# A change to a kernel

A Trainium2 kernel in raw Bass. Each change is traced through the code before it is run; then its result is given, and at the end why.

## The inputs

The reference program's inputs, by name, type and shape:

~~~text
x: float32 [512, 512]
src: int32 [16384]
dst: int32 [16384]
edge_attr_4: float32 [16384, 4]
edge_attr_8: float32 [16384, 8]
L0_gnn_W_q: float32 [512, 512]
L0_gnn_b_q: float32 [512]
L0_gnn_W_k: float32 [512, 512]
L0_gnn_b_k: float32 [512]
L0_gnn_W_v: float32 [512, 512]
L0_gnn_b_v: float32 [512]
L0_gnn_W_e: float32 [512, 512]
L0_gnn_b_e: float32 [512]
L0_gnn_W_o: float32 [512, 512]
L0_gnn_b_o: float32 [512]
L0_gnn_edge_emb: float32 [64]
L0_gnn_edge_attn: float32 [8, 64]
L0_gnn_ln_g: float32 [512]
L0_gnn_ln_b: float32 [512]
L0_mix_Wqkv: float32 [512, 1536]
L0_ffn_Wg: float32 [512, 8]
L0_ffn_bg: float32 [8]
L0_ffn_W1: float32 [8, 512, 1024]
L0_ffn_W3: float32 [8, 512, 1024]
L0_ffn_W2: float32 [8, 1024, 512]
L1_gnn_W: float32 [1024, 512]
L1_gnn_b: float32 [512]
L1_mix_W_qkv: float32 [512, 1536]
L1_mix_W_out: float32 [512, 512]
L1_mix_b_out: float32 [512]
L1_ffn_gate_w: float32 [8, 512]
L1_ffn_biases: float32 [8]
L1_ffn_w1: float32 [8, 512, 1024]
L1_ffn_w3: float32 [8, 512, 1024]
L1_ffn_w2: float32 [8, 1024, 512]
L1_ffn_sw1: float32 [512, 1024]
L1_ffn_sw3: float32 [512, 1024]
L1_ffn_sw2: float32 [1024, 512]
L2_gnn_Wq: float32 [512, 2048]
L2_gnn_bq: float32 [2048]
L2_gnn_Wk: float32 [512, 2048]
L2_gnn_bk: float32 [2048]
L2_gnn_Wv: float32 [512, 2048]
L2_gnn_bv: float32 [2048]
L2_gnn_Wskip: float32 [512, 2048]
L2_gnn_bskip: float32 [2048]
L2_gnn_Wlin: float32 [2048, 512]
L2_gnn_blin: float32 [512]
L2_gnn_gamma: float32 [512]
L2_gnn_beta: float32 [512]
L2_mix_qkv_w: float32 [1536, 512]
L2_mix_qkv_b: float32 [1536]
L2_mix_out_w: float32 [512, 512]
L2_mix_out_b: float32 [512]
L2_mix_ln_gamma: float32 [512]
L2_mix_ln_beta: float32 [512]
L2_ffn_w_gating: float32 [512, 16]
L2_ffn_w1: float32 [16, 512, 256]
L2_ffn_w2: float32 [16, 256, 512]
L3_gnn_W_up0: float32 [128, 128]
L3_gnn_W_up1: float32 [128, 128]
L3_gnn_W_mlp1: float32 [8, 64]
L3_gnn_W_mlp2: float32 [64, 64]
L3_gnn_W_mlp3: float32 [64, 64]
L3_gnn_W_mlp4: float32 [64, 512]
L3_gnn_W_out0: float32 [256, 128]
L3_gnn_W_out1: float32 [256, 128]
L3_mix_Wq: float32 [512, 512]
L3_mix_bq: float32 [512]
L3_mix_Wk: float32 [512, 512]
L3_mix_bk: float32 [512]
L3_mix_Wv: float32 [512, 512]
L3_mix_bv: float32 [512]
L3_mix_Wo: float32 [512, 512]
L3_mix_bo: float32 [512]
L3_mix_W1: float32 [512, 256]
L3_mix_b1: float32 [256]
L3_mix_W2: float32 [256, 512]
L3_mix_b2: float32 [512]
L3_mix_g1: float32 [512]
L3_mix_be1: float32 [512]
L3_mix_g2: float32 [512]
L3_mix_be2: float32 [512]
L3_ffn_input_patterns: float32 [256, 512]
L3_ffn_process_input_weights: float32 [1024, 256]
L3_ffn_process_values: float32 [1024, 256]
L3_ffn_output_input_weights: float32 [256, 256]
L3_ffn_output_patterns: float32 [256, 512]
~~~

## The kernel

This version passes the check below. Parts that the changes do not touch are left out, as marked.

~~~python
from contextlib import ExitStack
import numpy as np
import concourse.bass as bass
from concourse import mybir
P = 128
NODES = 512
DIM = 512
TILES = NODES // P
CHUNKS = DIM // P
EDGES = 16384
EDGE_TILES = EDGES // P
HEADS = 8
HEAD = DIM // HEADS
BANK = 512
SCRATCHES = 3
# ... lines 16 to 18 left out
F16 = mybir.dt.float16
I32 = mybir.dt.int32
# ... lines 21 to 27 left out
        self.engine, self.sem, self.count = engine, sem, 0
# ... lines 29 to 34 left out
        self.sem, self.value = sem, value
# ... lines 36 to 41 left out
        self.nc, self.stack = nc, stack
# ... lines 43 to 54 left out
    def sb(self, name, shape, dtype=F32):
        return self.stack.enter_context(self.nc.sbuf_tensor(name, shape, dtype))
# ... lines 57 to 65 left out
    def section(self, first, chunks=4, width=512):
        return self.wpool[:, first * 2048:first * 2048 + chunks * width].rearrange("p (c n) -> p c n", c=chunks)
    def bank(self, i):
        return self.psum[:, i, :]
class Stage:
    def __init__(self, core, name):
        self.core, self.name, self.sems = core, name, []
    def __enter__(self):
        core = self.core
# ... lines 75 to 79 left out
        self.block = self.opened.__enter__()
        return self
    def sem(self, name):
        s = self.core.nc.alloc_semaphore(name=f"{self.name}_{name}", num=self.numbers[len(self.sems)])
        self.sems.append(s)
        return s
# ... lines 86 to 89 left out
        self.core.used = [s.num for s in self.sems]
# ... lines 91 to 93 left out
def product(nc, core, out, pairs):
    n = len(pairs)
    for j, (left, right) in enumerate(pairs):
        if right is None:
            last = nc.tensor.transpose(out, left, core.ident[0:left.shape[0], 0:left.shape[0]])
        else:
            last = nc.tensor.matmul(out, left, right, start=(j == 0), stop=(j == n - 1))
    return last
def split_product(nc, out, pairs, start=True, stop=True):
    n = len(pairs)
    for j, ((left, left_low), (right, right_low)) in enumerate(pairs):
        nc.tensor.matmul(out, left, right, start=start and j == 0, stop=False)
        nc.tensor.matmul(out, left, right_low, start=False, stop=False)
        last = nc.tensor.matmul(out, left_low, right, start=False, stop=stop and j == n - 1)
    return last
class Tile:
    def __init__(self, parts, engine, loads=()):
        self.parts, self.engine, self.loads = parts, engine, loads
def products_stage(core, name, tiles, finish, issue=None, params=(), banks=8, ordered=False):
# ... lines 113 to 122 left out
            def _(sp):
                issue(sp)
        @st.block.tensor
        def _(pe):
            for t, tile in enumerate(tiles):
                for load in tile.loads:
                    load().wait(pe)
                if t >= banks:
                    pe.wait_ge(taken[tiles[t - banks].engine], place[t - banks] + 1)
                for rows, c0, c1, pairs in tile.parts:
                    last = product(nc, core, core.bank(t % banks)[0:rows, c0:c1], pairs)
                last.then_inc(filled, 1)
        if order["V"]:
            @st.block.vector
            def _(dve):
                for load in params:
                    load().wait(dve)
                for t in order["V"]:
                    dve.wait_ge(filled, t + 1)
                    if ordered and place[t] > 0:
                        dve.wait_ge(taken["V"], place[t])
                    finish(t, nc.vector, core.bank(t % banks), chain_v).then_inc(taken["V"], 1)
        if order["A"]:
            @st.block.scalar
            def _(act):
                for load in params:
                    load().wait(act)
                for t in order["A"]:
                    act.wait_ge(filled, t + 1)
                    finish(t, nc.scalar, core.bank(t % banks), chain_a).then_inc(taken["A"], 1)
def copy_out(nc, engine, out, in_):
    return nc.vector.tensor_copy(out, in_) if engine is nc.vector else nc.scalar.copy(out, in_)
def transpose_stage(core, name, dst, blocks):
    nc = core.nc
    tiles = [Tile([(P, i * P, (i + 1) * P, [(blocks(i, c), None)]) for i in range(TILES)], "VA"[c % 2])
             for c in range(CHUNKS)]
    products_stage(core, name, tiles, lambda t, e, ps, chain: copy_out(nc, e, dst[:, t, :], ps))
def rows_of(src):
    return lambda i, c: src[:, i, c * P:(c + 1) * P]
def norm_turn_stage(core, name, src, dst, dstT=None, scale=None, shift=None, add=None, issue=None, params=(), also=None):
    nc = core.nc
    stats, moments, deviation = core.stats, core.moments, core.deviation
    with Stage(core, name) as st:
        added, variance_ready, deviation_ready = st.sem("sum_ready"), st.sem("variance_ready"), st.sem("deviation_ready")
# ... lines 167 to 170 left out
            def _(sp):
                issue(sp)
        if add is not None:
            @st.block.gpsimd
            def _(pool):
                for i in range(TILES):
                    nc.gpsimd.tensor_tensor(src[:, i, :], src[:, i, :], add[:, i, :], ALU.add).then_inc(added, 1)
        @st.block.scalar
        def _(act):
            for i in range(TILES):
                act.wait_ge(variance_ready, i + 1)
                nc.scalar.activation(deviation[:, i, 1:2], deviation[:, i, 0:1], ACT.Sqrt).then_inc(deviation_ready, 1)
            for i in range(TILES if dstT is not None else 0):
                act.wait_ge(turned, i + 1)
                nc.scalar.copy(dstT[:, :, i * P:(i + 1) * P], core.bank(i).rearrange("p (c n) -> p c n", c=CHUNKS))
        @st.block.tensor
        def _(pe):
            for i in range(TILES if dstT is not None else 0):
                pe.wait_ge(normed, i + 1)
                product_of = [(core.bank(i)[:, c * P:(c + 1) * P], dst[:, i, c * P:(c + 1) * P]) for c in range(CHUNKS)]
                for out, block in product_of:
                    last = nc.tensor.transpose(out, block, core.ident[:])
                last.then_inc(turned, 1)
# ... lines 194 to 223 left out
def softmax_stage(core, name, units, width, scale=1.0, mask=None, weigh=None, normal=False, keep=None,
                  turned=None, values=None, per_value=1, finish=None, issue=None):
    nc = core.nc
    n, blocks = len(units), width // P
    scores, exps, sums, negmax = core.scores, core.exps, core.sums, core.negmax
# ... lines 229 to 238 left out
            def _(sp):
                issue(sp)
# ... lines 241 to 328 left out
        def _(sp):
            sp.dma_start(core.src_i[:], src_dram).then_inc(landed, 16)
            sp.dma_start(core.dst_i[:], dst_dram).then_inc(landed, 16)
            sp.dma_start(core.x[:], x_dram.rearrange("(i p) d -> p i d", p=P)).then_inc(x_landed, 16)
            sp.wait_ge(x_landed, 16)
        @st.block.gpsimd
        def _(pool):
            nc.gpsimd.memset(core.ident[:], 0.0).then_inc(made, 1)
            nc.gpsimd.memset(core.ones[:], 1.0)
            pool.wait_ge(made, 1)
            nc.gpsimd.affine_select(out=core.ident[:], in_=core.ident[:], compare_op=ALU.not_equal, fill=1.0, base=0,
                                    pattern=[[-1, P]], channel_multiplier=1)
            nc.gpsimd.iota(core.iota_i[:], [[1, NODES]], base=0, channel_multiplier=0).then_inc(made, 1)
        @st.block.vector
        def _(dve):
            dve.wait_ge(landed, 32)
            nc.vector.tensor_copy(core.src_f[:], core.src_i[:])
            nc.vector.tensor_copy(core.dst_f[:], core.dst_i[:])
            dve.wait_ge(made, 2)
            nc.vector.tensor_copy(core.iota[:], core.iota_i[:])
            nc.vector.tensor_copy(core.iota_half, core.iota_i[:])
# ... lines 350 to 390 left out
def weights(dram, cols=None):
    w = dram.rearrange("(c p) n -> p c n", p=P)
    return w if cols is None else w[:, :, cols[0]:cols[1]]
def linear_tiles(left, right, engines, loads=(), width=DIM):
# ... lines 395 to 397 left out
def turned_tiles(right, weight, engines, loads=(), first=0):
# ... lines 399 to 403 left out
    xn, xnT = core.xn, core.xnT
    with ExitStack() as local:
        core.open_pool(local, 11)
        def sb(name, shape, dtype=F32):
            return local.enter_context(nc.sbuf_tensor("g0_" + name, shape, dtype))
        part = [core.section(j) for j in range(11)]
        qT, kT, v, _, xe, mask = part[5:11]
        rows, cols = sb("rows", [P, 6, 512]), sb("cols", [P, 12])
# ... lines 412 to 454 left out
def store_stage(core, out_dram, src):
    nc = core.nc
    with Stage(core, "store") as st:
        stored = st.sem("output_stored")
        @st.block.sync
        def _(sp):
            sp.dma_start(out_dram.rearrange("(i p) d -> p i d", p=P), src[:]).then_inc(stored, 16)
            sp.wait_ge(stored, 16)
# ... lines 463 to 476 left out
        def bank(h):
            return core.bank(h).rearrange("p (c n) -> p c n", c=2)
        @st.block.gpsimd
        def _(pool):
            pool.wait_ge(tops_ready, 1)
            nc.gpsimd.partition_all_reduce(tops[:, 2:4], tops[:, 0:2], P, bass.bass_isa.ReduceOp.max).then_inc(tops_shared, 1)
# ... lines 483 to 560 left out
        def sb(name, shape, dtype=F32):
            return local.enter_context(nc.sbuf_tensor("m0_" + name, shape, dtype))
# ... lines 563 to 577 left out
            def _(sp):
                issue(sp)
# ... lines 580 to 586 left out
            def _(dve):
                for full, marks in ((qT, qlT), (kT, klT)):
                    pairs = full[:].rearrange("p c (n two) -> p c n two", two=2)
                    chain(nc.vector.tensor_tensor(marks[:], pairs[:, :, :, 0], pairs[:, :, :, 1], ALU.add))
                    chain(nc.vector.tensor_scalar(marks[:], marks[:], 0.5, None, ALU.mult))
# ... lines 592 to 633 left out
def linear_attention(core, name, q_turned, k_rows, v_rows, out, epsilon=0.0, factor=None):
# ... lines 635 to 637 left out
        def sb(n, shape):
            return local.enter_context(nc.sbuf_tensor(f"{name}_{n}", shape, F32))
# ... lines 640 to 666 left out
            def _(pe):
                for i in range(TILES):
                    rows = slice(i * P, (i + 1) * P)
                    for j in range(pairs):
                        last = product(nc, core, core.bank(2 * i)[:, j * P:(j + 1) * P], [(q_turned[:, j, rows], kv[:, j, :])])
                    for j in range(pairs if factor is None else 0):
                        last = product(nc, core, core.bank(2 * i + 1)[:, 2 * j:2 * j + 2], [(q_turned[:, j, rows], k_sum[:, j, :])])
                    last.then_inc(ready, 1)
# ... lines 675 to 690 left out
        def _(dve):
            for j, a in enumerate(x):
                nc.vector.tensor_scalar(scratch[j][:], a[:], 0.0, None, ALU.min).then_inc(clamped, 1)
            for j, a in enumerate(x):
                dve.wait_ge(exponed, j + 1)
                nc.vector.scalar_tensor_tensor(out=a[:], in0=a[:], scalar=0.0, in1=scratch[j][:], op0=ALU.max, op1=ALU.add)
        @st.block.scalar
        def _(act):
            for j in range(len(x)):
                act.wait_ge(clamped, j + 1)
                nc.scalar.activation(scratch[j][:], scratch[j][:], ACT.Exp).then_inc(exponed, 1)
# ... lines 702 to 707 left out
        rows = local.enter_context(nc.sbuf_tensor("m1_rows", [P, 1, 512], F32))
# ... lines 709 to 711 left out
            def _(sp):
                for j in range(3):
                    L[j] = core.load(sp, part[j], weights(w["m1_Wqkv"], (j * DIM, (j + 1) * DIM)))
                L[3] = core.load(sp, part[3], weights(w["m1_Wout"]))
                L["rows"] = core.load(sp, rows[:], w["m1_rows"].rearrange("(o r) n -> o r n", o=1).to_broadcast([P, 1, 512]))
# ... lines 717 to 733 left out
        rows = local.enter_context(nc.sbuf_tensor("m2_rows", [P, 5, 512], F32))
        cols = local.enter_context(nc.sbuf_tensor("m2_cols", [P, 4], F32))
# ... lines 736 to 764 left out
class Gate:
    def __init__(self, core, name, local, weight, bias, experts, columns, rule):
        def sb(n, shape, dtype=F32):
            return local.enter_context(core.nc.sbuf_tensor(f"{name}_{n}", shape, dtype))
        self.core, self.experts, self.rule, self.dram = core, experts, rule, (weight, bias)
        self.gate = sb("gate", [P, 4, columns])
        self.w_sb, self.b_sb = sb("weight", [P, 4, experts]), sb("bias", [P, experts])
        self.scores, self.biased = sb("scores", [P, 4, experts]), sb("biased", [P, 4, experts])
# ... lines 773 to 783 left out
        core, experts = self.core, self.experts
        self.bank = core.bank(bank)
# ... lines 786 to 797 left out
    def choose(self, dve):
        core, chain, gate, experts = self.core, self.chain, self.gate, self.experts
        nc = core.nc
        scores, biased, tops, tops_biased = self.scores, self.biased, self.tops, self.tops_biased
# ... lines 802 to 841 left out
def experts_stage(core, name, w1, w3, w2, gates, experts, raw, first_loads):
# ... lines 843 to 845 left out
    with ExitStack() as local, Stage(core, name) as st:
        def sb(n, shape, dtype=F32R):
            return local.enter_context(nc.sbuf_tensor(f"{name}_{n}", shape, dtype))
# ... lines 849 to 855 left out
        ready, silu_ready, h_ready = st.sem("products_ready"), st.sem("silu_ready"), st.sem("hidden_ready")
        h_rounded, h_split = st.sem("hidden_high_ready"), st.sem("hidden_split")
# ... lines 858 to 868 left out
        def piece_source(e, p):
            if p < 4:
                cols = slice((p // 2) * 512, (p // 2 + 1) * 512)
# ... lines 872 to 889 left out
        def _(pe):
            def one(e, b, last):
                for m in range(chunks):
                    if m >= 2:
                        pe.wait_ge(h_ready, chunks * e + m - 1)
                    for j in range(2):
# ... lines 896 to 899 left out
                        cols = slice((m % half) * P, (m % half + 1) * P)
# ... lines 901 to 966 left out
        def _(dve):
# ... lines 968 to 972 left out
            def one(e, b, last):
                for m in range(chunks):
# ... lines 975 to 978 left out
                    nc.vector.tensor_tensor(h_low[:, m, :], h[:, m % 2, :], h_high[:, m, :].bitcast(F32),
                                            ALU.subtract).then_inc(h_split, 1)
# ... lines 981 to 992 left out
            for c in range(CHUNKS):
                dve.wait_ge(x_rounded, c + 1)
                nc.vector.tensor_tensor(x_low[:, c, :], core.xnT[:, c, :], x_high[:, c, :].bitcast(F32),
                                        ALU.subtract).then_inc(x_split, 1)
# ... lines 997 to 999 left out
            over_experts(dve, one)
def layer0_ffn(core, w):
# ... lines 1002 to 1014 stand in the diff
L2_HIDDEN = 256
def capacity_gate_stage(core, weight, coefficient, place):
    nc = core.nc
    E = L2_EXPERTS
    with ExitStack() as local, Stage(core, "f2_gate") as st:
        def sb(n, shape, dtype=F32):
            return local.enter_context(nc.sbuf_tensor(f"f2g_{n}", shape, dtype))
        w_sb, raw, negmax, total = sb("weight", [P, 4, E]), sb("raw", [P, 4, E]), sb("negmax", [P, 4]), sb("total", [P, 4])
        tops, index, index_f = sb("tops", [P, 2, 4, 8]), sb("index", [P, 2, 4, 8], U32), sb("index_f", [P, 2, 4, 8])
        mask, position, kept = sb("mask", [P, 2, 4, E]), sb("position", [P, 2, 4, E]), sb("kept", [P, 2, 4, E])
        rest, share, before = sb("rest", [P, 4, E]), sb("share", [P, 2, 4]), sb("before", [P, P])
# ... lines 1026 to 1031 left out
        def _(sp):
            sp.dma_start(w_sb[:], weights(weight)).then_inc(landed, 16)
        @st.block.gpsimd
        def _(pool):
            nc.gpsimd.affine_select(out=before[:], in_=core.ones[:], compare_op=ALU.is_gt, fill=0.0, base=0,
                                    pattern=[[1, P]], channel_multiplier=-1).then_inc(before_ready, 1)
# ... lines 1038 to 1054 left out
        def _(act):
            act.wait_ge(maxima, 1)
            for i in range(TILES):
                last = nc.scalar.activation(raw[:, i, :], core.bank(0)[:, i * E:(i + 1) * E], ACT.Exp, bias=negmax[:, i:i + 1],
                                            accum_out=total[:, i:i + 1])
                last.then_inc(expd, 1)
# ... lines 1061 to 1101 left out
def layer2_ffn(core, w):
    nc = core.nc
    with ExitStack() as local:
        def sb(n, shape):
            return local.enter_context(nc.sbuf_tensor(f"f2_{n}", shape, F32))
# ... lines 1107 to 1113 left out
        W1 = [core.section(6 + b, 4, L2_HIDDEN) for b in range(2)]
        W2 = [core.section(8 + b, 2, DIM) for b in range(2)]
        pairs = L2_EXPERTS // 2
        L1, L2 = [], []
        def issue(sp):
# ... lines 1119 to 1125 stand in the diff
            combined, turned, entered = st.sem("combine_ready"), st.sem("combine_turned"), st.sem("inputs_ready")
            turn_copied, in_copied = st.sem("turned_copied"), st.sem("inputs_copied")
# ... lines 1128 to 1130 left out
            chained = st.sem("vector_chain")
            def load1(sp, e, b):
                sp.dma_start(W1[b], w["f2_W1"][bass.ds(e, 1)].rearrange("o (c p) n -> p (o c) n", p=P)).then_inc(landed1[b], 16)
            def load2(sp, e, b):
                sp.dma_start(W2[b], w["f2_W2"][bass.ds(e, 1)].rearrange("o (c p) n -> p (o c) n", p=P)).then_inc(landed2[b], 16)
            @st.block.sync
            def _(sp):
                with sp.Fori(1, pairs) as s:
                    for b in range(2):
                        sp.wait_ge(hid_ready, 2 * s + b - 1)
                        load1(sp, 2 * s + b, b)
                    for b in range(2):
                        sp.wait_ge(out_ready, 2 * s + b - 1)
                        load2(sp, 2 * s + b, b)
# ... lines 1145 to 1228 left out
def layer1_gnn(core, w):
    nc = core.nc
    with ExitStack() as local:
        core.open_pool(local, 3)
        sumT, W = core.section(0), core.section(1, 8, DIM)
        rows = local.enter_context(nc.sbuf_tensor("g1_rows", [P, 1, 512], F32))
# ... lines 1235 to 1263 left out
def layer2_gnn(core, w):
    nc = core.nc
    heads = 4
    with ExitStack() as local:
        core.open_pool(local, 12)
        def sb(name, shape):
            return local.enter_context(nc.sbuf_tensor("g2_" + name, shape, F32))
        rows, cols = sb("rows", [P, 7, 512]), sb("cols", [P, 48])
# ... lines 1272 to 1293 left out
        for n in range(heads):
# ... lines 1295 to 1301 left out
            products_stage(core, f"g2_qkv{n}",
                           turned_tiles(core.xnT, Wq, "A", [lambda: L["g2_Wq", n]]) + turned_tiles(core.xnT, Wk, "A", [lambda: L["g2_Wk", n]])
                           + linear_tiles(core.xnT, Wv, "V", [lambda: L["g2_Wv", n]]), finish,
                           params=[lambda: L["rows"], lambda: L["cols"]], issue=load_head(n, after_attention))
            softmax_stage(core, f"g2_attention{n}",
                          [[(qT[:, c, i * P:(i + 1) * P], kT[:, c, :]) for c in range(4)] for i in range(TILES)], NODES,
                          scale=DIM ** -0.5, mask=lambda u: mask[:, u, :], weigh=lambda u: core.edges_to[:, u, :],
# ... lines 1309 to 1324 left out
        norm_turn_stage(core, "g2_norm", v, core.branches, scale=rows[:, 5, :], shift=rows[:, 6, :])
MUL = 128
SILU_2MOM = 1.679177
GROUP = 4
BLOCKS = 8
def edges_stage(core, w, table, sums):
    nc = core.nc
    groups = EDGE_TILES // GROUP
    with ExitStack() as local, Stage(core, "g3_edges") as st:
# ... lines 1334 to 1342 stand in the diff
        raw = sb("messages", [P, 2, BLOCKS * MUL])
        high = [sb(f"messages_high_{b}", [P, GROUP, BLOCKS * MUL], F32R) for b in range(2)]
        low = [sb(f"messages_low_{b}", [P, GROUP, BLOCKS * MUL], F32R) for b in range(2)]
        hot = [sb(f"one_hots_{b}", [P, GROUP, NODES], F32R) for b in range(2)]
        params = st.sem("parameters_landed")
        feat_landed = [st.sem(f"features_landed_{b}") for b in range(2)]
        rows_landed = core.gather_sems
        attr_ready = st.sem("attributes_scaled")
        mlp_ready, mlp_made, tpw_ready = st.sem("mlp_products"), st.sem("mlp_silus"), st.sem("edge_weights_ready")
        t2_ready, vectors_ready, raw_ready = st.sem("w2_s0_ready"), st.sem("vector_a_ready"), st.sem("raw_messages_ready")
# ... lines 1353 to 1359 stand in the diff
        @st.block.sync
# ... lines 1361 to 1369 stand in the diff
                for b in range(2):
                    sp.wait_ge(mlp_ready, 3 * (2 * s + b) - 5)
                    features(2 * s + b, b)
        @st.block.gpsimd
        def _(pool):
            def gather(g, b, first):
                if not first:
                    pool.wait_ge(raw_ready, GROUP * g - GROUP)
                nc.gpsimd.tensor_copy(senders[:, b, :], core.src_i[:, bass.ds(GROUP * g, GROUP)])
                pool.drain()
                for j in range(GROUP):
# ... lines 1381 to 1408 stand in the diff
                    pe.wait_ge(message_ready, GROUP * g + GROUP)
                if half == 0 and not (first and r == 0):
                    pe.wait_ge(added, 4 * g + m + 1)
                out = core.bank(SUM_BANK if half == 0 else 4 + m)
                start, stop = (True, True) if half == 0 else (first, last)
                for j in range(GROUP):
                    for p, part in enumerate((high, low)):
                        done = nc.tensor.matmul(out, hot[b][:, j, m * P:(m + 1) * P],
                                                part[b][:, j, half * BANK:(half + 1) * BANK],
                                                start=start and j == 0 and p == 0, stop=stop and j == GROUP - 1 and p == 1,
# ... lines 1419 to 1424 left out
                    done.then_inc(group_read, 1)
            def group(g, b, use, sum_g, has_next=True, sum_first=False):
                def between(*products):
                    for r in products if sum_g is not None else ():
                        add_up(sum_g, r, 1 - b, first=sum_first)
                edge_weights(g, 2)
                between(0)
                edge_weights(g, 3)
                between(1)
                if has_next:
                    layer(g + 1, 1 - b, 0, use)
                between(2)
                if has_next:
                    layer(g + 1, 1 - b, 1, use)
                between(3, 4)
                if has_next:
                    layer(g + 1, 1 - b, 2, use)
                between(5)
                if has_next:
# ... lines 1444 to 1451 stand in the diff
            edge_weights(0, 1, first=True)
            group(0, 0, 1, None)
            group(1, 1, 2, 0, sum_first=True)
            with pe.Fori(1, groups // 2 - 1) as s:
                for b in range(2):
                    group(2 * s + b, b, s + 1 + b, 2 * s + b - 1)
            group(groups - 2, 0, groups // 2, groups - 3)
            group(groups - 1, 1, 0, groups - 2, has_next=False)
            for r in range(BLOCKS):
                add_up(groups - 1, r, 1, last=True)
        @st.block.scalar
        def _(act):
# ... lines 1464 to 1470 stand in the diff
                    last = nc.scalar.activation(raw[:, j % 2, (2 + 2 * m) * MUL:(3 + 2 * m) * MUL], t2[:, j % 2, :], ACT.Copy,
                                                scale=attr[:, bass.ds(4 * GROUP * g + 4 * j + m + 1, 1)])
                last.then_inc(vectors_ready, 1)
            def high_part(g, j, b, reused):
                if j == 0 and reused:
                    act.wait_ge(group_read, g - 1)
                act.wait_ge(vectors_ready, GROUP * g + j + 1)
                act.wait_ge(raw_ready, GROUP * g + j + 1)
                nc.scalar.copy(high[b][:, j, :], raw[:, j % 2, :]).then_inc(high_ready, 1)
            def group(g, b, reused=True, has_next=True):
                high_part(g, 0, b, reused)
                high_part(g, 1, b, reused)
                vectors(g, 2)
                high_part(g, 2, b, reused)
                if has_next:
                    hidden(g + 1, 0)
                vectors(g, 3)
                high_part(g, 3, b, reused)
                if has_next:
                    hidden(g + 1, 1)
                    hidden(g + 1, 2)
                    vectors(g + 1, 0)
                    vectors(g + 1, 1)
            act.wait_ge(attr_ready, 1)
            for n in range(3):
                hidden(0, n)
# ... lines 1497 to 1500 left out
            with act.Fori(1, groups // 2 - 1) as s:
# ... lines 1502 to 1506 left out
        def _(dve):
            def link(instruction, g, j, n):
                instruction.then_inc(chained, 1)
                dve.wait_ge(chained, (g * GROUP + j) * LINKS + n)
            def message(g, j, b, use):
                y = [attr[:, bass.ds(4 * GROUP * g + 4 * j + m, 1)] for m in range(4)]
                if j == 0:
                    dve.wait_ge(rows_landed[b], 16 * GROUP * use)
                dve.wait_ge(tpw_ready, GROUP * g + j + 1)
# ... lines 1516 to 1531 left out
            def low_part(g, j, b):
                dve.wait_ge(high_ready, GROUP * g + j + 1)
                nc.vector.tensor_scalar(hot[b][:, j, :], core.iota[:], core.dst_f[:, bass.ds(GROUP * g + j, 1)], None, ALU.is_equal)
                nc.vector.tensor_tensor(low[b][:, j, :], raw[:, j % 2, :], high[b][:, j, :].bitcast(F32),
                                        ALU.subtract).then_inc(message_ready, 1)
            def add(g, m):
                dve.wait_ge(summed, 4 * g + m + 1)
                if m == 0:
                    dve.wait_ge(added, 4 * g + 1)
                to = sums[:, m, 0:BANK]
                nc.vector.tensor_tensor(to, core.bank(SUM_BANK), to, ALU.add).then_inc(added, 1)
            def group(g, b, use, sum_g, has_next=True):
# ... lines 1544 to 1553 left out
                if sum_g is not None:
                    add(sum_g, 2)
                if has_next:
                    message(g + 1, 0, 1 - b, use[1])
                if sum_g is not None:
# ... lines 1559 to 1567 stand in the diff
            message(0, 0, 0, 1)
            message(0, 1, 0, 1)
            group(0, 0, (1, 1), None)
            group(1, 1, (1, 2), 0)
            with dve.Fori(1, groups // 2 - 1) as s:
                for b in range(2):
                    group(2 * s + b, b, (s + 1, s + 1 + b), 2 * s + b - 1)
            group(groups - 2, 0, (groups // 2, groups // 2), groups - 3)
# ... lines 1576 to 1581 left out
def layer3_gnn(core, w):
    nc = core.nc
    with ExitStack() as local:
        core.open_pool(local, 4)
        def sb(name, shape):
            return local.enter_context(nc.sbuf_tensor("g3_" + name, shape, F32))
        Wup, Wout = sb("Wup", [P, 2 * MUL]), sb("Wout", [P, 2, 2 * MUL])
        upT, up = core.section(2), core.section(3)
        sums = core.section(0, 4, BLOCKS * MUL)
# ... lines 1591 to 1606 left out
            def _(sp):
                sp.dma_start(table.rearrange("(i p) d -> p i d", p=P), up).then_inc(stored, 16)
                sp.wait_ge(stored, 16)
# ... lines 1610 to 1614 left out
        scale = 1.0 / (16.0 * 10.0)
# ... lines 1616 to 1625 left out
def flow_stage(core, q, k, v, kse, tmp, factor):
    nc = core.nc
    with ExitStack() as local, Stage(core, "m3_flow") as st:
        sink_in, source_out, sink, source = (local.enter_context(nc.sbuf_tensor(f"m3f_{n}", [P, 4, HEADS], F32))
                                             for n in ("sink_in", "source_out", "sink", "source"))
        total = local.enter_context(nc.sbuf_tensor("m3f_total", [P, HEADS], F32))
# ... lines 1632 to 1639 left out
        def _(act):
            nc.scalar.activation(q, q, ACT.Sigmoid).then_inc(sigmoids, 1)
            nc.scalar.activation(k, k, ACT.Sigmoid).then_inc(sigmoids, 1)
            act.wait_ge(clipped, 1)
            nc.scalar.activation(sink[:], sink[:], ACT.Sigmoid).then_inc(expd, 1)
            nc.scalar.activation(source[:], source[:], ACT.Exp).then_inc(expd, 1)
# ... lines 1646 to 1686 left out
def layer3_mixer(core, w):
    nc = core.nc
    with ExitStack() as local:
        core.open_pool(local, 12)
        part = [core.section(j) for j in range(12)]
        Wq, Wk, Wv, Wo, W1, q, k, v, s0, s1 = part[0:10]
        W1, W2 = core.section(4, 4, 256), core.section(10, 2, DIM)
        core.branch_tmp = part[11]
        rows = local.enter_context(nc.sbuf_tensor("m3_rows", [P, 9, 512], F32))
        cols = local.enter_context(nc.sbuf_tensor("m3_cols", [P, 2], F32))
# ... lines 1697 to 1709 left out
        products_stage(core, "m3_qkv",
# ... lines 1711 to 1713 left out
                       params=[lambda: L["rows"]])
# ... lines 1715 to 1725 left out
        products_stage(core, "m3_up", turned_tiles(s1, W1, "A", [lambda: L["W1"]]),
                       lambda t, e, ps, chain: nc.scalar.activation(uT[:, t, :], ps, ACT.Gelu, bias=cols[:, t:t + 1]),
                       params=[lambda: L["cols"]])
# ... lines 1729 to 1735 left out
def top_stage(core, acts, work, weights_out):
    nc = core.nc
    taken = -1.0e30
    with ExitStack() as local, Stage(core, "f3_top") as st:
        best, negmax, total = (local.enter_context(nc.sbuf_tensor(f"f3_{n}", [P, 4, s], F32))
# ... lines 1741 to 1745 left out
        def _(act):
            for i in range(TILES):
                act.wait_ge(maxima, i + 1)
                nc.scalar.activation(weights_out[:, i, :], acts[:, i, :], ACT.Exp, bias=negmax[:, i, :]).then_inc(expd, 1)
        @st.block.vector
        def _(dve):
            for r in range(TOP // 8):
                src = acts if r == 0 else work
                for i in range(TILES):
                    if r > 0:
                        dve.wait_ge(replaced, (r - 1) * TILES + i + 1)
                    nc.vector.max(best[:, i, :], src[:, i, :]).then_inc(found, 1)
                for i in range(TILES):
                    dve.wait_ge(found, r * TILES + i + 1)
                    if r == 0:
                        nc.vector.tensor_scalar(negmax[:, i, :], best[:, i, 0:1], -1.0, None, ALU.mult).then_inc(maxima, 1)
                    nc.vector.match_replace(work[:, i, :], best[:, i, :], src[:, i, :], taken).then_inc(replaced, 1)
# ... lines 1763 to 1770 left out
def layer3_ffn(core, w):
    nc = core.nc
    with ExitStack() as local:
        core.open_pool(local, 12)
        inT = core.section(0, 2, NODES)
        acts, work, attention = core.section(1, 4, PROCESS), core.section(3, 4, PROCESS), core.section(5, 4, PROCESS)
        attentionT = core.section(1, 8, NODES)
        ip, pw = core.section(7, 4, 256), core.section(8, 2, PROCESS)
        pv, ow, op = core.section(9, 8, 256), core.section(10, 2, 256), core.section(11, 2, DIM)
        aggT = core.section(3, 2, NODES)
        outT = core.section(4, 2, NODES)
        L = {}
# ... lines 1783 to 1789 stand in the diff
                       [Tile([(P, 0, 512, [(inT[:, c, i * P:(i + 1) * P], pw[:, c, n * 512:(n + 1) * 512]) for c in range(2)])], "A",
                             [lambda: L["pw"]]) for i in range(TILES) for n in range(2)],
# ... lines 1792 to 1799 left out
                       lambda t, e, ps, chain: nc.scalar.activation(outT[:, t, :], ps, ACT.Gelu))
        products_stage(core, "f3_patterns", linear_tiles(outT, op, "V", [lambda: L["op"]]),
# ... lines 1802 to 1835 stand in the diff
    return np.concatenate([np.reshape(v, (-1, DIM)) for v in vectors], axis=0)
def layout(a):
    g = a.__getitem__
    emb = np.concatenate([g("L0_gnn_edge_emb")] * HEADS)
    w = {
        "x": g("x"),
        "src": np.reshape(g("src"), (EDGE_TILES, P)).T, "dst": np.reshape(g("dst"), (EDGE_TILES, P)).T,
# ... lines 1843 to 1868 left out
        "g3_mlp4": g("L3_gnn_W_mlp4"),
# ... lines 1870 to 1874 left out
        "f3_ip": g("L3_ffn_input_patterns").T, "f3_pw": g("L3_ffn_process_input_weights").T,
        "f3_pv": g("L3_ffn_process_values"), "f3_ow": g("L3_ffn_output_input_weights").T,
# ... lines 1877 to 1883 stand in the diff
    arrays = layout({name: np.asarray(v) for name, v in inputs.items()})
# ... lines 1885 to 1890 stand in the diff
~~~

## The check

Each version is built for the chip and then run in the instruction-level simulator with its race detector on. The run must end, and the outputs must be finite and agree with the reference within bounds. A version can fail by a data race, a semaphore race, a deadlock, NaN or inf, wrong values, a read of memory that it has not written, or a refusal by the build. The simulator fills memory that was never written with NaN and refuses most reads of bytes that still belong to an earlier tile. The race detector takes semaphore waits and drains, with what follows from them, as order. Queue order serves between TensorE's matmuls and transposes, except in the row-tile case below; on another engine it does not order a compute instruction's write after an earlier compute instruction's read, whatever the distance. It also counts as data races, when nothing orders them, two engines on one PSUM bank and 32-partition quadrant, reads included; two matmuls from different row tiles of one tiling mode into one bank and quadrant; and two Pool instructions in which different Q7 cores both read or both write the same 16 partitions, the cores being counted from each operand's start partition. A wait on an engine's compute instruction covers its earlier compute instructions. Most reads of SBUF or PSUM bytes last written under another tensor's name are refused, padding included.

## Change 1, to the kernel above

~~~diff
--- before.py
+++ after.py
@@ -1002,13 +1002,13 @@
     with ExitStack() as local:
         gates = Gate(core, "f0_gate", local, w["f0_Wg"], w["f0_bg"], 8, 8, "softmax")
         raw, first_loads, issue = first_pieces(core, "f0", local, w["f0_W1"], w["f0_W3"], gates)
-        prepare(core, "f0", issue, add=core.branches)
+        prepare(core, "f0", issue, add=core.added)
         experts_stage(core, "f0_experts", w["f0_W1"], w["f0_W3"], w["f0_W2"], gates, 8, raw, first_loads)
 def layer1_ffn(core, w):
     with ExitStack() as local:
         gates = Gate(core, "f1_gate", local, w["f1_Wg"], w["f1_bg"], 8, 9, "sigmoid")
         raw, first_loads, issue = first_pieces(core, "f1", local, w["f1_W1"], w["f1_W3"], gates)
-        prepare(core, "f1", issue, add=core.branches)
+        prepare(core, "f1", issue, add=core.added)
         experts_stage(core, "f1_experts", w["f1_W1"], w["f1_W3"], w["f1_W2"], gates, 9, raw, first_loads)
 CAPACITY = 128
 L2_EXPERTS = 16
@@ -1119,7 +1119,7 @@
             for b in range(2):
                 L1.append(core.load(sp, W1[b], w["f2_W1"][b:b + 1].rearrange("o (c p) n -> p (o c) n", p=P)))
                 L2.append(core.load(sp, W2[b], w["f2_W2"][b:b + 1].rearrange("o (c p) n -> p (o c) n", p=P)))
-        prepare(core, "f2", issue, add=core.branches)
+        prepare(core, "f2", issue, add=core.added)
         capacity_gate_stage(core, w["f2_Wg"], coefficient, place)
         with Stage(core, "f2_experts") as st:
             landed1, landed2 = [st.sem(f"w1_landed_{b}") for b in range(2)], [st.sem(f"w2_landed_{b}") for b in range(2)]
@@ -1334,9 +1334,13 @@
         def sb(n, shape, dtype=F32):
             return local.enter_context(nc.sbuf_tensor("g3e_" + n, shape, dtype))
         attr = sb("attributes", [P, 4 * EDGE_TILES])
-        W1, W2, W3, W4 = sb("mlp1", [8, 64]), sb("mlp2", [64, P]), sb("mlp3", [64, P]), sb("mlp4", [64, 4 * MUL])
+        W1 = sb("mlp1", [8, P])
+        W_high = [sb(f"mlp{n + 2}_high", [P, width], F32R) for n, width in enumerate((P, P, 4 * MUL))]
+        W_low = [sb(f"mlp{n + 2}_low", [64, width], F32R) for n, width in enumerate((P, P, 4 * MUL))]
+        W_raw = [core.exps[:, 0, 0:P], core.exps[:, 1, 0:P], core.scores[:, 2, :]]
         feat = sb("features", [8, 2, GROUP * P])
-        hid = core.exps[0:64]
+        hid = core.exps
+        hid_parts = sb("hidden_parts", [P, 3, GROUP * P], F32R)
         senders = sb("senders", [P, 2, GROUP], I32)
         t2, dot = (core.scores[:, j, 0:2 * MUL].rearrange("p (b u) -> p b u", b=2) for j in range(2))
         gathered = [core.section(2 + b, GROUP, 4 * MUL) for b in range(2)]
@@ -1353,7 +1357,8 @@
         high_ready, message_ready = st.sem("high_parts_ready"), st.sem("messages_ready")
         summed, added, kept = st.sem("group_summed"), st.sem("sums_added"), st.sem("kept_sums_ready")
         group_read = st.sem("group_read")
-        chained, padded = st.sem("vector_chain"), st.sem("weights_padded")
+        chained, weights_split = st.sem("vector_chain"), st.sem("weights_split")
+        silu_ready, hid_rounded = st.sem("silus_ready"), st.sem("hidden_high_ready")
         LINKS = 3
         MLP_BANK, SUM_BANK = 0, 1
         tpw_bank = lambda j: core.bank(2 + j % 2)
@@ -1361,9 +1366,14 @@
         def _(sp):
             def features(g, b):
                 sp.dma_start(feat[:, b, :], w["g3_feat"][:, bass.ds(g * GROUP * P, GROUP * P)]).then_inc(feat_landed[b], 16)
-            for dst, name in ((attr, "g3_attr"), (W1, "g3_mlp1"), (W2, "g3_mlp2"), (W3, "g3_mlp3"), (W4, "g3_mlp4")):
-                src = w[name].rearrange("p t m -> p (t m)") if name == "g3_attr" else w[name]
-                sp.dma_start(dst[:, 0:src.shape[1]], src).then_inc(params, 16)
+            for cols in (slice(0, 64), slice(64, P)):
+                sp.dma_start(W1[:, cols], w["g3_mlp1"]).then_inc(params, 16)
+                for rows in (slice(0, 64), slice(64, P)):
+                    for n in range(2):
+                        sp.dma_start(W_raw[n][rows, cols], w[f"g3_mlp{n + 2}"]).then_inc(params, 16)
+            for rows in (slice(0, 64), slice(64, P)):
+                sp.dma_start(W_raw[2][rows], w["g3_mlp4"]).then_inc(params, 16)
+            sp.dma_start(attr[:], w["g3_attr"].rearrange("p t m -> p (t m)")).then_inc(params, 16)
             features(0, 0)
             features(1, 1)
             with sp.Fori(1, groups // 2) as s:
@@ -1381,28 +1391,44 @@
                     nc.gpsimd.indirect_dma_start(
                         out=gathered[b][:, j, :], out_offset=None, in_=table,
                         in_offset=bass.IndirectOffsetOnAxis(ap=senders[:, b, j:j + 1].bitcast(U32), axis=0)).then_inc(rows_landed[b], 16)
+            def low_hidden(g):
+                for n in range(3):
+                    pool.wait_ge(hid_rounded, 3 * g + n + 1)
+                    nc.gpsimd.tensor_tensor(hid_parts[64:P, n, :], hid[64:P, n, :], hid_parts[64:P, n, :].bitcast(F32),
+                                            ALU.subtract).then_inc(mlp_made, 1)
             gather(0, 0, True)
             gather(1, 1, True)
-            with pool.Fori(1, groups // 2) as s:
+            low_hidden(0)
+            with pool.Fori(0, groups // 2 - 1) as s:
                 for b in range(2):
-                    gather(2 * s + b, b, False)
+                    low_hidden(2 * s + b + 1)
+                    gather(2 * s + b + 2, b, False)
+            low_hidden(groups - 1)
         @st.block.tensor
         def _(pe):
-            hidden_weights = (W1, W2, W3)
+            def hidden_product(out, n, cols, transposed):
+                first = (W_high[n - 1][:], hid_parts[:, n - 1, cols])
+                second = (W_low[n - 1][:], hid_parts[0:64, n - 1, cols])
+                for j, (weight, hidden) in enumerate((first, second)):
+                    left, right = (hidden, weight) if transposed else (weight, hidden)
+                    last = nc.tensor.matmul(out, left, right, start=j == 0, stop=j == 1)
+                return last
             def layer(g, b, n, use):
                 if n == 0:
                     pe.wait_ge(feat_landed[b], 16 * use)
                 else:
                     pe.wait_ge(mlp_made, 3 * g + n)
-                right = feat[:, b, :] if n == 0 else hid[:, n - 1, :]
-                product(nc, core, core.bank(MLP_BANK)[0:hidden_weights[n].shape[1], :],
-                        [(hidden_weights[n][:], right)]).then_inc(mlp_ready, 1)
+                if n == 0:
+                    last = product(nc, core, core.bank(MLP_BANK), [(W1[:], feat[:, b, :])])
+                else:
+                    last = hidden_product(core.bank(MLP_BANK), n, slice(0, GROUP * P), False)
+                last.then_inc(mlp_ready, 1)
             def edge_weights(g, j, first=False):
                 if j == 0:
                     pe.wait_ge(mlp_made, 3 * g + 3)
                 if not first:
                     pe.wait_ge(raw_ready, GROUP * g + j - 1)
-                product(nc, core, tpw_bank(j), [(hid[:, 2, j * P:(j + 1) * P], W4[:])]).then_inc(tpw_ready, 1)
+                hidden_product(tpw_bank(j), 3, slice(j * P, (j + 1) * P), True).then_inc(tpw_ready, 1)
             def add_up(g, r, b, first=False, last=False):
                 m, half = r // 2, r % 2
                 if r == 0:
@@ -1444,8 +1470,7 @@
                     edge_weights(g + 1, 0)
                     edge_weights(g + 1, 1)
                 between(6, 7)
-            pe.wait_ge(params, 80)
-            pe.wait_ge(padded, 2)
+            pe.wait_ge(weights_split, 6)
             for n in range(3):
                 layer(0, 0, n, 1)
             edge_weights(0, 0, first=True)
@@ -1464,7 +1489,9 @@
             def hidden(g, n):
                 act.wait_ge(mlp_ready, 3 * g + n + 1)
                 scale = 8 ** -0.5 if n == 0 else SILU_2MOM / 8
-                nc.scalar.activation(hid[:, n, :], core.bank(MLP_BANK)[0:64, :], ACT.Silu, scale=scale).then_inc(mlp_made, 1)
+                nc.scalar.activation(hid[:, n, :], core.bank(MLP_BANK), ACT.Silu, scale=scale).then_inc(silu_ready, 1)
+                act.wait_ge(silu_ready, 3 * g + n + 1)
+                nc.scalar.copy(hid_parts[:, n, :], hid[:, n, :]).then_inc(hid_rounded, 1)
             def vectors(g, j):
                 act.wait_ge(t2_ready, GROUP * g + j + 1)
                 for m in range(3):
@@ -1559,9 +1586,12 @@
                     add(sum_g, 3)
                 if has_next:
                     message(g + 1, 1, 1 - b, use[1])
-            nc.vector.memset(W2[:, 64:P], 0.0).then_inc(padded, 1)
-            nc.vector.memset(W3[:, 64:P], 0.0).then_inc(padded, 1)
-            dve.wait_ge(params, 80)
+            dve.wait_ge(params, 16 * 13)
+            for n in range(3):
+                nc.vector.tensor_copy(W_high[n][:], W_raw[n]).then_inc(weights_split, 1)
+            dve.wait_ge(weights_split, 3)
+            for n in range(3):
+                nc.vector.tensor_tensor(W_low[n][:], W_raw[n][0:64], W_high[n][0:64].bitcast(F32), ALU.subtract).then_inc(weights_split, 1)
             nc.vector.tensor_scalar(attr[:], attr[:], SILU_2MOM / 8, None, ALU.mult).then_inc(attr_ready, 1)
             dve.wait_ge(attr_ready, 1)
             nc.vector.memset(sums[:], 0.0).then_inc(added, 1)
@@ -1783,7 +1813,7 @@
         def issue(sp):
             for name, dst in (("ip", ip), ("pw", pw), ("pv", pv), ("ow", ow), ("op", op)):
                 L[name] = core.load(sp, dst, weights(w["f3_" + name]))
-        prepare(core, "f3", issue, add=core.branches)
+        prepare(core, "f3", issue, add=core.added)
         products_stage(core, "f3_in", turned_tiles(core.xnT, ip, "A", [lambda: L["ip"]]),
                        lambda t, e, ps, chain: nc.scalar.activation(inT[:, t, :], ps, ACT.Gelu))
         products_stage(core, "f3_process",
@@ -1802,34 +1832,27 @@
                        lambda t, e, ps, chain: nc.vector.tensor_tensor(core.x[:, t, :], ps, core.x[:, t, :], ALU.add))
 def prepare(core, name, issue=None, add=None, also=None):
     norm_turn_stage(core, name + "_norm", core.x, core.xn, core.xnT, add=add, issue=issue, also=also)
-def run_layers(core, w):
+def run_layers(core, w, only):
     for layer in range(4):
-        GNN[layer](core, w)
-        MIXER[layer](core, w)
-        FFN[layer](core, w)
+        if only is None or only[1] == str(layer):
+            if only is None or only[0] == "g":
+                GNN[layer](core, w)
+            if only is None or only[0] == "m":
+                if only is not None:
+                    prepare(core, f"l{layer}a")
+                    clear_stage(core, core.branches)
+                MIXER[layer](core, w)
+            if only is None or only[0] == "f":
+                FFN[layer](core, w)
+def clear_stage(core, dst):
+    nc = core.nc
+    with Stage(core, "clear") as st:
+        @st.block.vector
+        def _(dve):
+            nc.vector.memset(dst[:], 0.0)
 GNN = [layer0_gnn, layer1_gnn, layer2_gnn, layer3_gnn]
 MIXER = [layer0_mixer, layer1_mixer, layer2_mixer, layer3_mixer]
 FFN = [layer0_ffn, layer1_ffn, layer2_ffn, layer3_ffn]
-def build(nc, w, out_dram):
-    with ExitStack() as stack:
-        core = Core(nc, stack)
-        sb = core.sb
-        core.x, core.xn, core.xnT = (sb(n, [P, 4, 512]) for n in ("x", "xn", "xnT"))
-        core.branches = sb("branches", [P, 4, 512])
-        core.edges_to, core.edges_from = sb("edges_to", [P, 4, 512]), sb("edges_from", [P, 4, 512])
-        core.ident, core.ones, core.iota = sb("ident", [P, P]), sb("ones", [P, P]), sb("iota", [P, NODES])
-        core.src_i, core.dst_i = sb("src_i", [P, EDGE_TILES], I32), sb("dst_i", [P, EDGE_TILES], I32)
-        core.src_f, core.dst_f = sb("src_f", [P, EDGE_TILES]), sb("dst_f", [P, EDGE_TILES])
-        core.stats, core.moments, core.deviation = sb("stats", [P, 4, 6]), sb("moments", [P, 4, 2]), sb("deviation", [P, 4, 3])
-        core.scores, core.exps = (sb(n, [P, SCRATCHES, 512]) for n in ("scores", "exps"))
-        core.iota_half = core.exps[:, 0, 0:NODES // 2].bitcast(F16)
-        core.iota_i = core.scores[:, 0, :].bitcast(I32)
-        core.sums, core.negmax = sb("sums", [P, 32]), sb("negmax", [P, 32])
-        setup_stage(core, w["src"], w["dst"], w["x"])
-        adjacency_stage(core)
-        transpose_stage(core, "edges_from", core.edges_from, rows_of(core.edges_to))
-        run_layers(core, w)
-        store_stage(core, out_dram, core.x)
 def columns(*vectors):
     return np.concatenate([np.reshape(v, (-1, P)).T for v in vectors], axis=1)
 def row_pack(*vectors):
@@ -1877,7 +1900,7 @@
         "f3_op": g("L3_ffn_output_patterns"),
     }
     return {name: np.ascontiguousarray(v) for name, v in w.items()}
-def kernel(**inputs):
+def kernel(only=None, **inputs):
     import concourse.bacc as bacc
     from concourse.bass_utils import run_bass_kernel_spmd
     nc = bacc.Bacc("TRN2", target_bir_lowering=False, num_devices=1)
@@ -1885,6 +1908,29 @@
     w = {name: nc.dram_tensor("in_" + name, v.shape, mybir.dt.from_np(v.dtype), kind="ExternalInput").ap()
          for name, v in arrays.items()}
     out = nc.dram_tensor("out", (NODES, DIM), F32, kind="ExternalOutput").ap()
-    build(nc, w, out)
+    build(nc, w, out, only)
+    if only is not None:
+        return nc, {"in_" + name: v for name, v in arrays.items()}
     r = run_bass_kernel_spmd(nc, [{"in_" + name: v for name, v in arrays.items()}], core_ids=[0])
     return r.results[0]["out"]
+def build(nc, w, out_dram, only=None):
+    with ExitStack() as stack:
+        core = Core(nc, stack)
+        sb = core.sb
+        core.x, core.xn, core.xnT = (sb(n, [P, 4, 512]) for n in ("x", "xn", "xnT"))
+        core.branches = sb("branches", [P, 4, 512])
+        core.edges_to, core.edges_from = sb("edges_to", [P, 4, 512]), sb("edges_from", [P, 4, 512])
+        core.ident, core.ones, core.iota = sb("ident", [P, P]), sb("ones", [P, P]), sb("iota", [P, NODES])
+        core.src_i, core.dst_i = sb("src_i", [P, EDGE_TILES], I32), sb("dst_i", [P, EDGE_TILES], I32)
+        core.src_f, core.dst_f = sb("src_f", [P, EDGE_TILES]), sb("dst_f", [P, EDGE_TILES])
+        core.stats, core.moments, core.deviation = sb("stats", [P, 4, 6]), sb("moments", [P, 4, 2]), sb("deviation", [P, 4, 3])
+        core.scores, core.exps = (sb(n, [P, SCRATCHES, 512]) for n in ("scores", "exps"))
+        core.iota_half = core.exps[:, 0, 0:NODES // 2].bitcast(F16)
+        core.iota_i = core.scores[:, 0, :].bitcast(I32)
+        core.sums, core.negmax = sb("sums", [P, 32]), sb("negmax", [P, 32])
+        core.added = core.branches if only is None else None
+        setup_stage(core, w["src"], w["dst"], w["x"])
+        adjacency_stage(core)
+        transpose_stage(core, "edges_from", core.edges_from, rows_of(core.edges_to))
+        run_layers(core, w, only)
+        store_stage(core, out_dram, core.branches if only is not None and only[0] != "f" else core.x)
~~~

### Trace

**Step 1. The diff, hunk by hunk.**
- Four `prepare` calls take `add=core.added` in place of `core.branches`.
- `edges_stage` buffers: `W1` becomes `[8, P]`. `W_high` has three tiles on 128 partitions, `W_low` three on 64, and `W_raw` lies in `core.exps` and `core.scores`. `hid` covers all of `core.exps`, and `hid_parts` is `[P, 3, 512]` in F32R.
- Semaphores: `padded` goes; `weights_split`, `silu_ready` and `hid_rounded` come.
- Sync: the parameter DMAs become duplicated loads.
- Pool: `low_hidden` is new, the `Fori` is shifted, and Pool now increments `mlp_made`.
- Tensor: `hidden_product` issues two matmuls; the start wait changes.
- Scalar: `hidden` becomes Silu, wait, rounding copy.
- Vector: the memsets become weight splits.
- `run_layers`, `kernel` and `build` gain `only`, and `clear_stage` is new.

**Step 2. The `only` plumbing.** With `only=None`, `core.added = core.branches` is set before `run_layers`. Every layer runs and `store_stage` gets `core.x`. `clear_stage` is never reached. The order of the work is as before.

**Step 3. Space.** The stage grows, so the visible bytes per partition are added.
- Core: six 8192 tensors make 49152; `ident` and `ones` 1024; `iota` 2048; the four index tensors 2048; the small ones 432; `scores` and `exps` 12288. That is 66992.
- Layer: the pool of 4 sections is 32768, `Wup` 1024, `Wout` 2048. The running sum is 102832.
- Stage: `attr` 2048, `W1` 512, `W_high` 3072, `W_low` 3072, `feat` 4096, `hid_parts` 6144, `senders` 32, `raw` 8192, `high` 32768, `low` 32768, `hot` 16384. That is 109088.

The total is 211920, against about 208 KiB by the Trainium skill's SBUF page. It fits by about 900 bytes, provided the omitted lines allocate no more than that.

**Step 4. Parameter loads.** For each of two `cols` there are 1 + 4 DMAs, so 10; `g3_mlp4` adds 2 and `attr` 1, which gives 13. `dve.wait_ge(params, 16 * 13)` asks for all of them. `W_raw[0]` and `W_raw[1]` are filled in four 64×64 quarters, and `W_raw[2]` in two halves, so nothing is read unwritten. PE starts at `weights_split` 6, behind the DVE reads. ACT overwrites `hid[:, 0, :]`, which aliases `W_raw[0]`, only after `mlp_ready` 1, so the raw weights are dead by then. `t2` and `dot` use `scores` rows 0 and 1, while `W_raw[2]` uses row 2.

**Step 5. Values.** The duplicated columns of `W1` and `W_high` give the same hidden rows in partitions 0–63 and 64–127. The first matmul contracts 128 rows, where rows 0–63 hold the high part and rows 64–127 the low part, against duplicated `W_high`. The second adds `W_low` times the high part. The sum is high·Wh + low·Wh + high·Wl, as a split product should be. `start=j == 0` opens the group and the second matmul accumulates. The row sizes are 128 and 64, so these are not two row tiles of one tiling mode.

**Step 6. ACT, Pool and PE over `hid`, `hid_parts` and bank 0.** For g = 0, n = 0: `mlp_ready` 1, Silu, `silu_ready` 1, copy, `hid_rounded` 1, Pool subtract, `mlp_made` 1, and PE `layer(0, 0, 1, 1)` waits `mlp_made` 1. Bank 0 is rewritten after ACT read it, through that chain. For a middle trip, `hidden(g+1, 2)` waits `mlp_ready` 3g+6; that layer follows `edge_weights(g, 3)` on PE, so the old `hid_parts[:, 2]` has been read. `layer(g+1, 0)` follows `edge_weights(g, 0)`, which waited `mlp_made` 3g+3, so Pool has read the old `hid`. These accesses are ordered.

**Step 7. Pool loop counts and deadlock.** `Fori(0, 15)` runs s = 0..14: `low_hidden` 1..30 and `gather` 2..31, then `low_hidden(31)`. Each group appears once. `gather(g+1)` after `low_hidden(g)` waits `raw_ready` 4g, the messages of group g-1, which need only earlier gathers and earlier hidden layers. No cycle appears in the printed lines.

**Step 8. Pool against Pool.** `low_hidden` works on `hid_parts[64:P, n, :]`, with start partition 64. Counted from the start partition, cores 0–3 serve partitions 64–127. `nc.gpsimd.tensor_copy(senders[:, b, :], core.src_i[...])` starts at partition 0, so there cores 4–7 serve 64–127. Both instructions read and both write those partitions through different cores. Does anything order the two?

From a gather to the next `low_hidden`, `pool.drain()` stands between them: ordered.

From `low_hidden` to the next gather, take s = 0, b = 0: `low_hidden(1)` ends with n = 2, which raises `mlp_made` to 6. `gather(2, 0, False)` then does `pool.wait_ge(raw_ready, GROUP * g - GROUP)`, value 4. `raw_ready` 4 comes from `message(0, 3)`, which needs `tpw_ready` 4 from `edge_weights(0, 3)`. PE issues that before `layer(1, ...)`, so it cannot follow `low_hidden(1)`. The first message that depends on `mlp_made` 6 is `message(1, 0)`, which makes `raw_ready` 5. The drain comes only after the copy.

At a middle trip, g = 10: `low_hidden(10)` and then `gather(11)` waiting `raw_ready` 40, while a dependent message gives 41. The last trip, `low_hidden(30)` and `gather(31)` waiting 120, has the same gap of one.

**Step 9. Does Pool queue order help?** The Trainium skill's GPSIMD page says that a core begins instruction N+1 once its own share of N is done, and that consecutive Pool instructions are no barrier between cores. The bytes of `senders` and `hid_parts` are disjoint, but the check counts different cores on the same 16 partitions, reads included, as a data race. It names no condition on equal addresses. The three subtracts among themselves all start at 64, so their cores agree.

**Step 10. Weighing.** Space, counts, values and cross-engine order close. The Pool pair in step 8 stays unordered on every loop trip: the subtract at start partition 64 and the `senders` copy at start partition 0, with a wait one message short of covering it. The forecast is a data race reported between these two Pool instructions, first at `low_hidden(1)` against `gather(2)`.

Verdict before the run: it fails with a data race (chance of passing: 17 in 100).

### Result

The version failed with a data race.

~~~text
RaceCondition: Serialization hazard (Pool instruction with Q7 core 4 reading SBUF partitions 64-79 then Pool instruction with Q7 core 0 reading SBUF partitions 64-79): the earlier instruction completes at semaphore $165 >= 64 and engine Pool has only waited for $165 >= 0 when the current instruction issues; two Q7 cores both reading, or both writing, the same 16 SBUF partitions at the same time can corrupt data and hang the Pool engine (seen on trn2 hardware). Make the Pool engine wait for the earlier instruction's completion before it issues the current one.
Earlier instruction:
I-12284 :  PL DMACopy out=[dt.float32@pool_8_set+7680:[[8192, 128], [1, 512]]] in=[dt.float32@node_table_set:[[512, 512], [1, 512]], dt.uint32@g3e_senders_set+7:[[8, 128], [1, 1]], R[Pool_last_index_12282]] queue=qPoolDynamic mode=Copy oob_is_err=True cce_op=AluOpType.bypass single_packet=False ant_dge_precooked=False  update:S[sender_rows_landed_1]+=16
Current instruction:
I-12286 :  PL TensorTensor wait:S[g3_edges_hidden_high_ready]>=1 out=[dt.float32r@g3e_hidden_parts_set+98304:[[1536, 64], [1, 512]]] in=[dt.float32@exps_set+98304:[[1536, 64], [1, 512]], dt.float32@g3e_hidden_parts_set+98304:[[1536, 64], [1, 512]]] op=AluOpType.subtract  update:S[g3_edges_mlp_silus]++1
~~~

## Trying a fix

The earlier instruction is the last DMA of `gather(1, 1, True)`: it reads `senders` from partition 0, so core 4 reads partitions 64-79, and completes at `sender_rows_landed_1` 64. The current one is the first subtract of the new `low_hidden(0)`; it starts at partition 64, so core 0 reads 64-79. `pool.drain()` stands before the four DMAs, so it orders none of them; Pool has waited for 0. The same slip recurs after every loop gather. In the other direction, step 8's `senders` copy follows subtracts that `raw_ready` does not cover. This repair uses two waits: 16 * GROUP * use after each gather's DMAs, and `mlp_made` 3 * g before each later copy. Placed in `gather`, they cover every call.

~~~diff
--- before.py
+++ after.py
@@ -1383,7 +1383,8 @@
         @st.block.gpsimd
         def _(pool):
-            def gather(g, b, first):
+            def gather(g, b, first, use):
                 if not first:
                     pool.wait_ge(raw_ready, GROUP * g - GROUP)
+                    pool.wait_ge(mlp_made, 3 * g)
                 nc.gpsimd.tensor_copy(senders[:, b, :], core.src_i[:, bass.ds(GROUP * g, GROUP)])
                 pool.drain()
@@ -1392,4 +1393,5 @@
                         out=gathered[b][:, j, :], out_offset=None, in_=table,
                         in_offset=bass.IndirectOffsetOnAxis(ap=senders[:, b, j:j + 1].bitcast(U32), axis=0)).then_inc(rows_landed[b], 16)
+                pool.wait_ge(rows_landed[b], 16 * GROUP * use)
             def low_hidden(g):
                 for n in range(3):
@@ -1397,11 +1399,11 @@
                     nc.gpsimd.tensor_tensor(hid_parts[64:P, n, :], hid[64:P, n, :], hid_parts[64:P, n, :].bitcast(F32),
                                             ALU.subtract).then_inc(mlp_made, 1)
-            gather(0, 0, True)
-            gather(1, 1, True)
+            gather(0, 0, True, 1)
+            gather(1, 1, True, 1)
             low_hidden(0)
             with pool.Fori(0, groups // 2 - 1) as s:
                 for b in range(2):
                     low_hidden(2 * s + b + 1)
-                    gather(2 * s + b + 2, b, False)
+                    gather(2 * s + b + 2, b, False, s + 2)
             low_hidden(groups - 1)
         @st.block.tensor
~~~

Before `gather(g)`, groups 0 to g-1 have raised `mlp_made` to 3 * g, so that wait is exact and needs only earlier Pool work. Group 2s + b + 2 is use s + 2 of its buffer, matching the count `message` uses. Each landing wait follows its own four DMAs, so neither wait adds a cycle. No space is added. The remaining risk is a fault elsewhere in the enlarged stage, such as space or a left-out line, hidden by this early stop. Chance of passing: 82 in 100.

The patched version passed the check.

The run confirms that both waits together satisfy the check without a deadlock; the patched version was not run on a chip. The patch cures the reported fault and keeps the change. It gives up the overlap of the row DMAs with the next subtracts. The `mlp_made` wait was not tested alone, so its need is not proven by a run. Some order is needed there by the code, but not that wait in particular: the check also takes drains as order, so a drain before the `senders` copy is another candidate, not run.

## Why change 1 failed

The deciding rule comes from the check and the message: two Pool instructions in which different Q7 cores both read or both write the same 16 partitions, the cores being counted from each operand's start partition, must be ordered by the completion of the earlier one. An indirect gather is such an instruction, complete only when its DMA semaphore has its count; a drain issued before it cannot stand for that. Before the change the printed Pool work of this stage had no operand starting at 64. A chip can be harmed too: the message reports corruption and Pool hangs on trn2 hardware.

The trace in hindsight. The trace's forecast of a data race was right. Step 8 found the mechanism, start 64 against start 0 on Pool, but on another pair than the one reported.

Step 8 is false at "`pool.drain()` stands between them: ordered": the indirect DMAs are issued after that drain.

Step 10 is false at "first at `low_hidden(1)` against `gather(2)`": the first is the gather of `gather(1, 1, True)` against `low_hidden(0)`.

Step 8's own pair, the subtract and then the `senders` copy, is likely a second hazard (not run alone); its wait is one message short as stated, and the patched version orders it with the `mlp_made` wait.

Step 3 rested on omitted lines for further allocations; the patched version's pass shows that the tensors fit.

To carry over. When a Pool instruction is added beside others whose operands start at another partition, find the pairs in which different cores both read or both write the same 16 partitions, indirect DMAs included, and check that the earlier of each pair is known to be complete before the later one issues. For an indirect DMA that is its completion semaphore at full count; a drain before the DMA does not cover it.
